# A change to a kernel

A Trainium2 kernel in raw Bass. Each change is traced through the code before it is run; then its result is given, and at the end why.

## The inputs

From the reference program:

~~~python
kernel_name = 'mk_xattn_ffn_d4_seqx_r8_3d7530'
~~~

The reference program's inputs, by name, type and shape:

~~~text
x: float32 [64, 64, 128]
ctx_1024: float32 [64, 64, 128]
L0_xattn_Wq: float32 [128, 128]
L0_xattn_bq: float32 [128]
L0_xattn_Wk: float32 [128, 128]
L0_xattn_bk: float32 [128]
L0_xattn_Wv: float32 [128, 128]
L0_xattn_bv: float32 [128]
L0_xattn_Wo: float32 [128, 128]
L0_xattn_bo: float32 [128]
L0_ffn_router_w: float32 [8, 128]
L0_ffn_expert_w1: float32 [8, 512, 128]
L0_ffn_expert_b1: float32 [8, 512]
L0_ffn_expert_w2: float32 [8, 128, 512]
L0_ffn_expert_b2: float32 [8, 128]
L1_xattn_Wq: float32 [128, 128]
L1_xattn_bq: float32 [128]
L1_xattn_Wk: float32 [128, 128]
L1_xattn_bk: float32 [128]
L1_xattn_Wv: float32 [128, 128]
L1_xattn_bv: float32 [128]
L1_xattn_Wo: float32 [128, 128]
L1_xattn_bo: float32 [128]
L1_ffn_router_w: float32 [16, 128]
L1_ffn_router_b: float32 [16]
L1_ffn_w1: float32 [16, 128, 512]
L1_ffn_b1: float32 [16, 512]
L1_ffn_w2: float32 [16, 512, 128]
L1_ffn_b2: float32 [16, 128]
L2_xattn_igate_w: float32 [8, 384]
L2_xattn_igate_b: float32 [8]
L2_xattn_fgate_w: float32 [8, 384]
L2_xattn_fgate_b: float32 [8]
L2_xattn_out_w: float32 [128]
L2_ffn_Wr: float32 [8, 128]
L2_ffn_W1: float32 [8, 128, 512]
L2_ffn_b1: float32 [8, 512]
L2_ffn_W2: float32 [8, 512, 128]
L2_ffn_b2: float32 [8, 128]
L2_ffn_fw1: float32 [128, 512]
L2_ffn_fb1: float32 [512]
L2_ffn_fw2: float32 [512, 128]
L2_ffn_fb2: float32 [128]
L3_xattn_Wq: float32 [128, 128]
L3_xattn_bq: float32 [128]
L3_xattn_Wk: float32 [128, 128]
L3_xattn_bk: float32 [128]
L3_xattn_Wv: float32 [128, 128]
L3_xattn_bv: float32 [128]
L3_xattn_Wo: float32 [128, 128]
L3_xattn_bo: float32 [128]
L3_ffn_w1: float32 [512, 128]
L3_ffn_conv_w: float32 [512, 1, 3]
L3_ffn_conv_b: float32 [512]
L3_ffn_w2: float32 [128, 512]
~~~

## The kernel

This version passes the check below. Parts that the changes do not touch are left out, as marked.

~~~python
import numpy as np
from contextlib import ExitStack
import concourse.bass as bass
from concourse import mybir
FP32 = mybir.dt.float32
BF16 = mybir.dt.bfloat16
I32 = mybir.dt.int32
U32 = mybir.dt.uint32
ALU = mybir.AluOpType
ACT = mybir.ActivationFunctionType
AX = mybir.AxisListType
B, S, C = 64, 64, 128
TOK = B * S
P = 128
TILES = TOK // P
GT = 4
GROUP = GT * P
NG = TILES // GT
PAIRS = GT
LN_EPS = 1e-5
FF = 512
FK = FF // P
MAX_E = 16
TOP_K = 2
SLOTS = (TOK * TOP_K // P + MAX_E + 2) * P
class Chain:
    def __init__(self, engine, sem, per=0):
        self.engine, self.sem, self.per, self.base, self.n = engine, sem, per, 0, 0
    def start(self, i):
        assert self.n in (0, self.per), (self.n, self.per)
        self.base, self.n = i * self.per, 0
    def done(self, instruction):
        self.n += 1
        instruction.then_inc(self.sem, 1)
    def sync(self):
        self.engine.wait_ge(self.sem, self.base + self.n)
    def step(self, instruction):
        self.done(instruction)
        self.sync()
class Kit:
    def __init__(self, nc, A, ctx):
        self.nc, self.A = nc, A
# ... lines 43 to 52 stand in the diff
        self.expert_out = nc.dram_tensor("expert_rows", (SLOTS, C), FP32, kind="Internal").ap()
        self.marks = ctx.enter_context(nc.semaphore("marks"))
        self.minus_half = sb("minus_half", [P, GT])
        self.ident = sb("identity", [P, P])
    def passed(self, engine):
        engine.sem_inc(self.marks, 1)
def scoped(nc, stack, tag):
    sb = lambda name, shape, dt=FP32: stack.enter_context(nc.sbuf_tensor(f"{tag}_{name}", shape, dt))
    ps = lambda name, shape, dt=FP32: stack.enter_context(nc.psum_tensor(f"{tag}_{name}", shape, dt))
    taken = []
    def clear():
        if taken:
            nc.clear_and_free_semaphores(taken)
            nc.all_engine_barrier()
    stack.callback(clear)
    def sem(name):
        taken.append(nc.alloc_semaphore(name=f"{tag}_{name}"))
        return taken[-1]
    return sb, ps, sem
LN_STEPS = 2 * GT
def layernorm(nc, v, chain, x_group, xn, stats, mv, var, var_ready, rstd, rstd_ready, turn, passed):
    for j in range(GT):
        chain.done(nc.vector.bn_stats(stats[:, j, :], x_group(j)))
    chain.sync()
    passed(v)
# ... lines 78 to 80 left out
    nc.vector.tensor_scalar(var[:, :], mv[:, :, 1], LN_EPS, None, ALU.add).then_inc(var_ready, 1)
    v.wait_ge(rstd_ready, turn + 1)
    for j in range(GT):
        ins = nc.vector.tensor_scalar(xn[:, j, :], x_group(j), mv[:, j, 0:1], rstd[:, j:j + 1], ALU.subtract, ALU.mult)
    return ins
def inverse_root(nc, pool, var, var_ready, rstd, rstd_ready, minus_half, turn):
    pool.wait_ge(var_ready, turn + 1)
    nc.gpsimd.tensor_tensor(rstd[:, :], var[:, :], minus_half[:, :], ALU.pow).then_inc(rstd_ready, 1)
def load_x(kit):
    nc, A = kit.nc, kit.A
    with ExitStack() as st:
        _, _, sem = scoped(nc, st, "load")
        loaded = sem("loaded")
        block = st.enter_context(nc.Block())
        @block.vector
        def _(v):
            nc.vector.memset(kit.minus_half[:, :], -0.5)
        @block.sync
        def _(sp):
            sp.dma_start(kit.X[:, :, :], A["x"].rearrange("(t p) c -> p t c", p=P)).then_inc(loaded, 16)
            sp.dma_start(kit.ident[:, :], A["ident"]).then_inc(loaded, 16)
            sp.wait_ge(loaded, 32)
def store_x(kit, out):
    nc = kit.nc
    with ExitStack() as st:
        _, _, sem = scoped(nc, st, "store")
        stored = sem("stored")
        block = st.enter_context(nc.Block())
        @block.sync
# ... lines 110 to 337 stand in the diff
        self.experts = routed + fallback
        most = TOK * TOP_K // P + self.experts - 1
        self.tiles = most + most % 2
MOES = {
    "L0_ffn": Moe(8, None, 0, "probs_sum"),
    "L1_ffn": Moe(16, -(-5 * TOK * TOP_K // (4 * 16)), 0, "kept_softmax"),
    "L2_ffn": Moe(8, int(1.25 * (TOK * TOP_K / 8)), 1, "probs_clip"),
}
def load_experts(kit, sp, tag):
    A, E = kit.A, MOES[tag].experts
    sp.dma_start(kit.W1[:, 0:E, :], A[f"{tag}_w1"]).then_inc(kit.experts_in, 16)
    sp.dma_start(kit.W2[:, 0:E, :, :], A[f"{tag}_w2"]).then_inc(kit.experts_in, 16)
    sp.dma_start(kit.B1[:, 0:E, :], A[f"{tag}_b1"]).then_inc(kit.experts_in, 16)
    sp.dma_start(kit.B2[:, 0:E, :], A[f"{tag}_b2"].unsqueeze(0).to_broadcast([P, E, C])).then_inc(kit.experts_in, 16)
    kit.experts_loaded += 64
def load_now(kit, tag):
    with ExitStack() as st:
        block = st.enter_context(kit.nc.Block())
        @block.sync
        def _(sp):
            load_experts(kit, sp, tag)
def moe(kit, tag):
# ... lines 360 to 365 stand in the diff
        r.logits = sb("logits", [P, TILES, MOES[tag].routed])
        r.gate = sb("gate", [P, TOP_K, TILES])
        r.slot_out = sb("slot_out", [P, TILES, TOP_K], I32)
        r.slot_back = sb("slot_back", [P, TILES, TOP_K], I32)
        r.tile_expert = sb("tile_expert", [1, MOES[tag].tiles], I32)
        load_now(kit, tag)
        router(kit, tag, r)
        plan(kit, tag, r)
        dispatch(kit, tag, r)
        run_experts(kit, tag, r)
        combine(kit, tag, r)
class Route:
    pass
def router(kit, tag, r):
    nc, A, m = kit.nc, kit.A, MOES[tag]
    E = m.routed
    with ExitStack() as st:
        sb, ps, sem = scoped(nc, st, tag + "_r")
        wr = sb("wr", [C, E])
        br = sb("br", [P, E])
        stats, mv, var, rstd = sb("stats", [P, GT, 6]), sb("mv", [P, GT, 2]), sb("var", [P, GT]), sb("rstd", [P, GT])
        xn, xnT = sb("xn", [P, GT, C]), sb("xnT", [C, GROUP])
        lg = sb("lg", [P, GT, E])
        top, top_i = sb("top", [P, GT, 8]), sb("top_i", [P, GT, 8], U32)
        p_x, p_l = ps("p_x", [P, GROUP]), ps("p_l", [P, 512])
        weights, var_ready, rstd_ready, xn_ready = sem("weights"), sem("var_ready"), sem("rstd_ready"), sem("xn_ready")
        xT_ps, xnT_ready, logits_ps, kept, dve = sem("xT_ps"), sem("xnT_ready"), sem("logits_ps"), sem("kept"), sem("dve")
        N_WEIGHTS = 32
        X = kit.X
        block = st.enter_context(nc.Block())
        @block.sync
        def _(sp):
            sp.dma_start(wr[:, :], A[f"{tag}_router_w"]).then_inc(weights, 16)
            sp.dma_start(br[:, :], A[f"{tag}_router_b"].rearrange("(a c) -> a c", a=1).to_broadcast([P, E])).then_inc(weights, 16)
        @block.gpsimd
        def _(pool):
            with pool.Fori(0, NG) as g:
                inverse_root(nc, pool, var, var_ready, rstd, rstd_ready, kit.minus_half, g)
        @block.tensor
        def _(pe):
            pe.wait_ge(weights, N_WEIGHTS)
            with pe.Fori(0, NG) as g:
                pe.wait_ge(xn_ready, g + 1)
                for j in range(GT):
                    ins = nc.tensor.transpose(p_x[:, j * P:(j + 1) * P], xn[:, j, :], kit.ident[:, :])
                ins.then_inc(xT_ps, 1)
                pe.wait_ge(xnT_ready, g + 1)
# ... lines 413 to 416 left out
        def _(act):
            with act.Fori(0, NG) as g:
                act.wait_ge(xT_ps, g + 1)
                nc.scalar.activation(xnT[:, :], p_x[:, :], ACT.Copy).then_inc(xnT_ready, 1)
                act.wait_ge(xn_ready, g + 1)
                nc.scalar.activation(kit.XN[:, bass.ds(g * GT, GT), :], xn[:, :, :], ACT.Copy).then_inc(kept, 1)
        @block.vector
        def _(v):
            c = Chain(v, dve, LN_STEPS + 2 * GT + 4)
            v.wait_ge(weights, N_WEIGHTS)
            with v.Fori(0, NG) as g:
                c.start(g)
                v.wait_ge(kept, g)
                layernorm(nc, v, c, lambda j: X[:, bass.ds(g * GT + j, 1), :].squeeze(1), xn, stats, mv, var, var_ready,
                          rstd, rstd_ready, g, kit.passed).then_inc(xn_ready, 1)
# ... lines 432 to 448 left out
def plan(kit, tag, r):
    nc, A, m = kit.nc, kit.A, MOES[tag]
    E, R, T = m.experts, m.routed, TILES
    with ExitStack() as st:
        sb, ps, sem = scoped(nc, st, tag + "_p")
# ... lines 454 to 460 left out
        open_, over = sb("open", [P, T]), sb("over", [P, T])
# ... lines 462 to 467 left out
        block = st.enter_context(nc.Block())
        ROUNDS = 1 if not m.fallback else E
        @block.sync
        def _(sp):
            sp.dma_start(earlier[:, :], A["earlier"]).then_inc(consts, 16)
            sp.dma_start(ones[:, :], A["ones"]).then_inc(consts, 16)
            sp.dma_start(iota[:, :], A["iota"].to_broadcast([P, 128])).then_inc(consts, 16)
        @block.scalar
        def _(act):
            act.wait_ge(exps, 1)
            nc.scalar.activation(ex[:, :, :], ex[:, :, :], ACT.Exp)
            nc.scalar.activation(pr[:, :, :], pr[:, :, :], ACT.Exp).then_inc(exps, 1)
        @block.tensor
        def _(pe):
            pe.wait_ge(consts, 48)
            for n in range(ROUNDS):
                pe.wait_ge(asked, n + 1)
                src = both[:, n, :] if m.fallback else both[:, :, :]
                width = T if m.fallback else E * T
                nc.tensor.matmul(p_in[:, 0:width], earlier[:, :], src, start=True, stop=True)
                nc.tensor.matmul(p_tot[:, 0:width], ones[:, :], src, start=True, stop=True).then_inc(counted, 1)
# ... lines 489 to 591 left out
def dispatch(kit, tag, r):
    nc = kit.nc
    with ExitStack() as st:
        sb, _, sem = scoped(nc, st, tag + "_d")
        rows, where = sb("rows", [P, GT, C]), sb("where", [P, GT, TOP_K], I32)
        staged = [sem(f"staged{j}") for j in range(GT)]
        sent = [sem(f"sent{j}") for j in range(GT)]
        block = st.enter_context(nc.Block())
        @block.vector
        def _(v):
            with v.Fori(0, NG) as g:
                for j in range(GT):
                    v.wait_ge(sent[j], 32 * g)
                    nc.vector.tensor_copy(rows[:, j, :], kit.XN[:, bass.ds(g * GT + j, 1), :].squeeze(1))
                    nc.vector.tensor_copy(where[:, j, :], r.slot_out[:, bass.ds(g * GT + j, 1), :].squeeze(1)).then_inc(staged[j], 1)
# ... lines 607 to 618 left out
def run_experts(kit, tag, r):
    nc, m = kit.nc, MOES[tag]
    T = m.tiles
    HALF = FF // 2
    with ExitStack() as st:
        sb, ps, sem = scoped(nc, st, tag + "_e")
        xin, xT = sb("xin", [P, 2, C]), sb("xT", [C, 2, P])
        w1 = [sb(f"w1_{i}", [C, FF]) for i in range(2)]
        b1 = sb("b1", [P, 2, FK])
        hT, y = [sb(f"hT{i}", [P, FK, P]) for i in range(2)], sb("y", [P, 2, C])
        p_x, p_h, p_y = ([ps(f"{n}{i}", [P, 512]) for i in range(2)] for n in ("p_x", "p_h", "p_y"))
        in_done, out_done = [sem(f"in_done{i}") for i in range(2)], [sem(f"out_done{i}") for i in range(2)]
        x_ps, xT_ready, w1a_ready, w1b_ready, b1_ready, h_ps, hb_ready, g_ready, y_ps, y_ready = (
            sem(n) for n in "x_ps xT_ready w1a_ready w1b_ready b1_ready h_ps hb_ready g_ready y_ps y_ready".split())
        experts = (kit.experts_in, kit.experts_loaded)
        block = st.enter_context(nc.Block())
        def expert(engine, i):
            return engine.value_load(r.tile_expert[0:1, bass.ds(i, 1)], min_val=0, max_val=m.experts - 1)
        def steps(engine, body):
# ... lines 638 to 643 left out
        def _(sp):
            def load(i, s, half, first):
                if not first:
                    sp.wait_ge(x_ps, i - 1)
                sp.dma_start(xin[:, s, :], kit.packed[bass.ds(i * P, P), :]).then_inc(in_done[s], 16)
            steps(sp, load)
# ... lines 650 to 696 left out
        def _(v):
            def rows(i, s, half, first):
# ... lines 699 to 734 left out
        def _(pe):
            def rows(i, s, half, first=False):
# ... lines 737 to 776 left out
def combine(kit, tag, r):
    nc = kit.nc
    with ExitStack() as st:
        sb, _, sem = scoped(nc, st, tag + "_c")
        rows, where = sb("rows", [P, GT, TOP_K, C]), sb("where", [P, GT, TOP_K], I32)
        staged, used, dve = sem("staged"), [sem(f"used{j}") for j in range(GT)], sem("dve")
        here = [sem(f"here{j}") for j in range(GT)]
        block = st.enter_context(nc.Block())
# ... lines 785 to 807 left out
def attention(kit, tag):
    nc, A = kit.nc, kit.A
    SCALE = C ** -0.5
    NB = GROUP // S
    with ExitStack() as st:
        sb, ps, sem = scoped(nc, st, tag)
        w = {n: sb(n, [C, C]) for n in ("Wq", "Wk", "Wv", "Wo")}
        bias = {n: sb(n, [C, 1]) for n in ("bq", "bk", "bv")}
        bo = sb("bo", [P, C])
        cT = sb("cT", [C, GROUP])
        stats, mv, var, rstd = sb("stats", [P, GT, 6]), sb("mv", [P, GT, 2]), sb("var", [P, GT]), sb("rstd", [P, GT])
        xn, xnT = sb("xn", [P, GT, C]), sb("xnT", [C, GROUP])
        QT, KT, V = sb("QT", [C, GROUP]), sb("KT", [C, GROUP]), sb("V", [S, NB, C])
        Pm, mx, su = sb("Pm", [P, PAIRS, S]), sb("mx", [P, PAIRS]), sb("su", [P, PAIRS])
        PT, aT = sb("PT", [S, GROUP]), sb("aT", [C, GROUP])
        p_x, p_q, p_k, p_s, p_t, p_a = (ps(n, [P, 512]) for n in ("p_x", "p_q", "p_k", "p_s", "p_t", "p_a"))
        p_v = ps("p_v", [P, 1024])
        weights, ctx_in, var_ready, rstd_ready = (sem(n) for n in ("weights", "ctx_in", "var_ready", "rstd_ready"))
        xn_ready, xT_ps, xnT_ready, q_ps, k_ps, v_ps = (sem(n) for n in ("xn_ready", "xT_ps", "xnT_ready", "q_ps", "k_ps", "v_ps"))
        qT_ready, kT_ready, v_ready, s_ps, d_ready, e_ready = (sem(n) for n in ("qT_ready", "kT_ready", "v_ready", "s_ps", "d_ready", "e_ready"))
        p_ready, t_ps, pT_ready, a_ps, a_ready, y_ps, bo_added, dve = (
            sem(n) for n in ("p_ready", "t_ps", "pT_ready", "a_ps", "a_ready", "y_ps", "bo_added", "dve"))
        N_WEIGHTS = 16 * 8
        X = kit.X
        block = st.enter_context(nc.Block())
        @block.sync
        def _(sp):
            for n in w:
                sp.dma_start(w[n][:, :], A[f"{tag}_{n}"]).then_inc(weights, 16)
            for n in bias:
                sp.dma_start(bias[n][:, :], A[f"{tag}_{n}"].rearrange("(c a) -> c a", a=1)).then_inc(weights, 16)
            sp.dma_start(bo[:, :], A[f"{tag}_bo"].rearrange("(a c) -> a c", a=1).to_broadcast([P, C])).then_inc(weights, 16)
            with sp.Fori(0, NG) as g:
                sp.wait_ge(v_ps, g)
                sp.dma_start(cT[:, :], A["ctxT"][:, bass.ds(g * GROUP, GROUP)]).then_inc(ctx_in, 16)
        @block.gpsimd
        def _(pool):
            pool.wait_ge(weights, N_WEIGHTS)
            with pool.Fori(0, NG) as g:
                xg = X[:, bass.ds(g * GT, GT), :]
                inverse_root(nc, pool, var, var_ready, rstd, rstd_ready, kit.minus_half, g)
                pool.wait_ge(xn_ready, g + 1)
                nc.gpsimd.tensor_tensor(xg, xg, bo[:, :].unsqueeze(1).to_broadcast([P, GT, C]), ALU.add).then_inc(bo_added, 1)
# ... lines 851 to 873 left out
                nc.vector.tensor_scalar(KT[:, :], p_k[:, :], bias["bk"][:, :], None, ALU.add).then_inc(kT_ready, 1)
# ... lines 875 to 883 left out
                nc.vector.scalar_tensor_tensor(aT[:, :], p_a[:, :], bias["bv"][:, :], xnT[:, :], ALU.add, ALU.add).then_inc(a_ready, 1)
# ... lines 885 to 893 left out
                nc.tensor.matmul(p_k[:, :], w["Wk"][:, :], cT[:, :], start=True, stop=True).then_inc(k_ps, 1)
                for b in range(NB):
                    ins = nc.tensor.matmul(p_v[0:S, b * C:(b + 1) * C], cT[:, b * S:(b + 1) * S], w["Wv"][:, :], start=True, stop=True)
# ... lines 897 to 902 left out
                nc.tensor.matmul(p_q[:, :], w["Wq"][:, :], xnT[:, :], start=True, stop=True).then_inc(q_ps, 1)
# ... lines 904 to 924 left out
                    ins = nc.tensor.matmul(p_x[:, j * C:(j + 1) * C], aT[:, j * P:(j + 1) * P], w["Wo"][:, :], start=True, stop=True)
                ins.then_inc(y_ps, 1)
def mlstm(kit, tag):
    nc, A = kit.nc, kit.A
    H, DH = 8, 16
    HH = H // 2
    NB = GROUP // S
    VW = 2 * 2 * DH + 2
# ... lines 933 to 935 left out
        sb, ps, sem = scoped(nc, st, tag)
# ... lines 937 to 939 left out
        head_mask, half_mask, fold = sb("head_mask", [P, HH]), sb("half_mask", [P, C]), sb("fold", [P, S])
# ... lines 941 to 944 left out
        cT, c2 = sb("cT", [C, GROUP]), sb("c2", [P, NB, C])
        stats, mv, var, rstd = sb("stats", [P, GT, 6]), sb("mv", [P, GT, 2]), sb("var", [P, GT]), sb("rstd", [P, GT])
        xn, xnT = sb("xn", [P, GT, C]), sb("xnT", [C, GROUP])
        QT = sb("QT", [C, NB, 2, S])
        Km = sb("Km", [C, 2, 2, HH, S])
        V2 = sb("V2", [P, NB, 2, VW])
# ... lines 951 to 962 left out
        minus_half = sb("minus_half", [P, PAIRS * 2 * HH])
        p_x, p_g, p_q, p_t, p_o = (ps(n, [P, 512]) for n in ("p_x", "p_g", "p_q", "p_t", "p_o"))
# ... lines 965 to 969 left out
        N_WEIGHTS = 16 * 12
        X = kit.X
        SET_UP = 16
        block = st.enter_context(nc.Block())
# ... lines 974 to 1181 left out
                def values(j):
                    pe.wait_ge(s_["c_ready"], PAIRS * g + j + 1)
                    if j >= 1:
                        pe.wait_ge(s_["cT_ready"], PAIRS * g + j)
                    for i in range(4):
                        ins = nc.tensor.transpose(p_t[:, i * P:(i + 1) * P], Cm[:, j % 2, i * P:(i + 1) * P], kit.ident[:, :])
                    ins.then_inc(s_["t_ps"], 1)
# ... lines 1189 to 1221 left out
    nc, A = kit.nc, kit.A
    TAPS = 3
    NB = 2
    ROUND = 1.5 * 2.0 ** 23
    with ExitStack() as st:
        sb, ps, sem = scoped(nc, st, tag)
        w1, w2 = sb("w1", [C, FF]), sb("w2", [P, FK, C])
# ... lines 1229 to 1233 left out
        stats, mv, var, rstd = sb("stats", [P, GT, 6]), sb("mv", [P, GT, 2]), sb("var", [P, GT]), sb("rstd", [P, GT])
        xn = sb("xn", [P, GT, C])
# ... lines 1236 to 1240 left out
        p_x, p_w = ps("p_x", [P, 512]), ps("p_w", [P, 512])
        p_h = [ps(f"p_h{i}", [P, FF]) for i in range(2)]
        p_t = [ps(f"p_t{i}", [P, 2 * FF], BF16) for i in range(2)]
        p_y = [ps(f"p_y{i}", [P, 512]) for i in range(2)]
        weights, set_up, w_ps, var_ready, rstd_ready = (sem(n) for n in ("weights", "set_up", "w_ps", "var_ready", "rstd_ready"))
        xn_ready, xT_ps, xT_ready, h_ps, hb_ready, s_ready, hq_ready, hT_ps, hT_ready, y_ps, y_done, dve = (
            sem(n) for n in "xn_ready xT_ps xT_ready h_ps hb_ready s_ready hq_ready hT_ps hT_ready y_ps y_done dve".split())
        N_WEIGHTS = 16 * 8
        X = kit.X
        block = st.enter_context(nc.Block())
        @block.sync
        def _(sp):
            for dst, src in ((w1[:, :], A[f"{tag}_w1"]), (w2[:, :, :], A[f"{tag}_w2"]), (ones[:, :], A["ones"])):
                sp.dma_start(dst, src).then_inc(weights, 16)
            for k in range(TAPS):
                sp.dma_start(taps[:, k, :], A[f"{tag}_conv_w"][k:k + 1, :].to_broadcast([P, FF])).then_inc(weights, 16)
            sp.dma_start(conv_b[:, :], A[f"{tag}_conv_b"].rearrange("(a c) -> a c", a=1).to_broadcast([P, FF])).then_inc(weights, 16)
            sp.dma_start(wq[:, 0:P], A["ident"]).then_inc(weights, 16)
        @block.gpsimd
        def _(pool):
            with pool.Fori(0, NG) as g:
                inverse_root(nc, pool, var, var_ready, rstd, rstd_ready, kit.minus_half, g)
# ... lines 1263 to 1390 left out
        sb, _, sem = scoped(nc, st, "clear")
        zeros = sb("zeros", [P, SLOTS // P * C // 2])
        zeroed, cleared = sem("zeroed"), sem("cleared")
        block = st.enter_context(nc.Block())
        @block.vector
        def _(v):
            nc.vector.memset(zeros[:, :], 0.0).then_inc(zeroed, 1)
        @block.sync
        def _(sp):
            sp.wait_ge(zeroed, 1)
            half = SLOTS // 2
            for h in range(2):
                sp.dma_start(kit.packed[h * half:(h + 1) * half, :].rearrange("(p n) c -> p (n c)", p=P), zeros[:, :]).then_inc(cleared, 16)
            sp.wait_ge(cleared, 32)
def build(nc, A, out, phases=range(8)):
    with ExitStack() as ctx:
        kit = Kit(nc, A, ctx)
        load_x(kit)
        clear_lists(kit)
        steps = [lambda: mha(kit, "L0_xattn"), lambda: moe(kit, "L0_ffn"), lambda: attention(kit, "L1_xattn"),
                 lambda: moe(kit, "L1_ffn"), lambda: mlstm(kit, "L2_xattn"), lambda: moe(kit, "L2_ffn"), lambda: mha(kit, "L3_xattn"),
                 lambda: quantised_ffn(kit, "L3_ffn")]
# ... lines 1413 to 1433 left out
    bias = lambda b: np.ascontiguousarray(b.reshape(-1, FK, P).transpose(2, 0, 1))
# ... lines 1435 to 1445 left out
    r["fold"] = np.tile(np.eye(S, dtype=np.float32), (2, 1))
# ... lines 1447 to 1468 left out
def kernel(**inputs):
# ... lines 1470 to 1472 left out
    arrays, A = {}, {}
    for name, a in arrays_for(inputs).items():
        arrays[f"in_{name}_dram"] = a
        A[name] = nc.dram_tensor(f"in_{name}_dram", a.shape, mybir.dt.from_np(a.dtype), kind="ExternalInput").ap()
# ... lines 1477 to 1480 left out
~~~

## The check

Each version is built for the chip and then run in the instruction-level simulator with its race detector on. The run must end, and the outputs must be finite and agree with the reference within bounds. A version can fail by a data race, a semaphore race, a deadlock, NaN or inf, wrong values, a read of memory that it has not written, or a refusal by the build. The simulator fills memory that was never written with NaN and refuses most reads of bytes that still belong to an earlier tile. The race detector takes semaphore waits and drains, with what follows from them, as order. Queue order serves between TensorE's matmuls and transposes, except in the row-tile case below; on another engine it does not order a compute instruction's write after an earlier compute instruction's read, whatever the distance. It also counts as data races, when nothing orders them, two engines on one PSUM bank and 32-partition quadrant, reads included; two matmuls from different row tiles of one tiling mode into one bank and quadrant; and two Pool instructions in which different Q7 cores both read or both write the same 16 partitions, the cores being counted from each operand's start partition. A wait on an engine's compute instruction covers its earlier compute instructions. Most reads of SBUF or PSUM bytes last written under another tensor's name are refused, padding included.

## Change 1, to the kernel above

~~~diff
--- before.py
+++ after.py
@@ -43,10 +43,6 @@
         sb = lambda name, shape, dt=FP32: ctx.enter_context(nc.sbuf_tensor(name, shape, dt))
         self.X = sb("residual", [P, TILES, C])
         self.XN = sb("normed", [P, TILES, C])
-        self.W1 = sb("expert_w1", [C, MAX_E, FF])
-        self.W2 = sb("expert_w2", [P, MAX_E, FK, C])
-        self.B1 = sb("expert_b1", [P, MAX_E, FK])
-        self.B2 = sb("expert_b2", [P, MAX_E, C])
         self.experts_in = ctx.enter_context(nc.semaphore("experts_in"))
         self.experts_loaded = 0
         self.packed = nc.dram_tensor("packed_rows", (SLOTS, C), FP32, kind="Internal").ap()
@@ -110,228 +106,320 @@
         def _(sp):
             sp.dma_start(out.rearrange("(t p) c -> p t c", p=P), kit.X[:, :, :]).then_inc(stored, 16)
             sp.wait_ge(stored, 16)
+def pipelined(engine, steps, count, step, loop_from, loop_to):
+    assert (loop_to - loop_from) % 2 == 0
+    def plain(a, b):
+        for n in range(a, b):
+            step(n, n % 2, lambda i: 0 <= i < count, lambda i, k: i >= k)
+    plain(steps[0], loop_from)
+    with engine.Fori(0, (loop_to - loop_from) // 2) as m:
+        for u in range(2):
+            step(m * 2 + (loop_from + u), (loop_from + u) % 2, lambda i: True, lambda i, k: True)
+    plain(loop_to, steps[1])
 def mha(kit, tag):
-    nc, A = kit.nc, kit.A
+    nc = kit.nc
     H, DH = 16, C // 16
     HH = H // 2
-    SCALE = DH ** -0.5
     VW = 2 * 2 * DH + 2
     with ExitStack() as st:
-        sb, ps, sem = scoped(nc, st, tag)
-        w = {n: sb(n, [C, C]) for n in ("Wq", "Wk", "Wv", "Wo")}
-        bias = {n: sb(n, [C, 1]) for n in ("bq", "bk", "bv")}
+        sb, _, _ = scoped(nc, st, tag)
+        QT, KT = sb("QT", [C, TOK]), sb("KT", [C, TOK])
+        V2 = sb("V2", [P, TILES, 2 * HH // 2, VW])
+        mha_project(kit, tag, QT, KT, V2, DH, VW)
+        mha_attend(kit, tag, QT, KT, V2, H, DH, HH, VW)
+def mha_project(kit, tag, QT, KT, V2, DH, VW):
+    nc, A = kit.nc, kit.A
+    NB = GROUP // S
+    with ExitStack() as st:
+        sb, ps, sem = scoped(nc, st, tag + "_p")
+        w = {n: sb(n, [C, C]) for n in ("Wq", "Wk", "Wv")}
+        bias = {n: sb(n, [C, 1]) for n in ("bq", "bk")}
         bo = sb("bo", [P, C])
-        head_mask = sb("head_mask", [P, HH])
         half_mask = sb("half_mask", [P, C])
-        cT = sb("cT", [C, GROUP // S, 2, S])
+        cT = [sb(f"cT{i}", [C, NB, 2, S]) for i in range(2)]
         stats, mv, var, rstd = sb("stats", [P, GT, 6]), sb("mv", [P, GT, 2]), sb("var", [P, GT]), sb("rstd", [P, GT])
-        xn, xnT = sb("xn", [P, GT, C]), sb("xnT", [C, GROUP])
-        QT, KT = sb("QT", [C, GROUP // S, 2, S]), sb("KT", [C, GROUP])
-        fold = sb("fold", [P, S])
-        Km = sb("Km", [C, 2, 2, HH, S])
-        V2 = sb("V2", [P, PAIRS, 2 * HH // 2, VW])
-        Pm = sb("Pm", [P, 2, H * S])
-        mx = sb("mx", [P, 2, H])
-        PT = sb("PT", [P, H * S])
-        rs = sb("rs", [P, 2, H])
-        O = sb("O", [P, PAIRS, 2, 2, C // 2])
-        OT = sb("OT", [C, GROUP])
-        p_misc = ps("p_misc", [P, GROUP])
-        p_s = [ps(f"p_s{i}", [P, H * S]) for i in range(2)]
-        p_t = [ps(f"p_t{i}", [P, H * S // 2]) for i in range(2)]
-        p_o = ps("p_o", [P, 512])
-        weights, ctx_in = sem("weights"), sem("ctx_in")
-        xn_ready, xT_ps, xnT_ready = sem("xn_ready"), sem("xT_ps"), sem("xnT_ready")
-        q_ps, k_ps, v_ps = sem("q_ps"), sem("k_ps"), sem("v_ps")
-        qT_ready, kT_ready, v_ready, km_ready = sem("qT_ready"), sem("kT_ready"), sem("v_ready"), sem("km_ready")
-        s_ps, d_ready, p_ready, t_ps, pT_ready = sem("s_ps"), sem("d_ready"), sem("p_ready"), sem("t_ps"), sem("pT_ready")
-        o_ps, o_ready, oT_ps, oT_ready, y_ps = sem("o_ps"), sem("o_ready"), sem("oT_ps"), sem("oT_ready"), sem("y_ps")
-        var_ready, rstd_ready = sem("var_ready"), sem("rstd_ready")
-        bo_added, ones_set, dve = sem("bo_added"), sem("ones_set"), sem("dve")
+        xn, xnT = [sb(f"xn{i}", [P, GT, C]) for i in range(2)], [sb(f"xnT{i}", [C, GROUP]) for i in range(2)]
+        p_x, p_k, p_q = ps("p_x", [P, 512]), ps("p_k", [P, 512]), ps("p_q", [P, 512])
+        p_v = [ps(f"p_v{i}", [P, 512]) for i in range(2)]
+        wkv_in, rest_in = sem("wkv_in"), sem("rest_in")
+        ctx_in = [sem(f"ctx_in{i}") for i in range(2)]
+        var_ready, rstd_ready, xn_ready, xT_ps, xnT_ready, q_ps, k_ps, v_ps, qT_ready, kT_ready, v_ready, dve, ones_set, bo_added = (
+            sem(n) for n in "var_ready rstd_ready xn_ready xT_ps xnT_ready q_ps k_ps v_ps qT_ready kT_ready v_ready dve ones_set bo_added".split())
         X = kit.X
         block = st.enter_context(nc.Block())
+        span = (-1, NG + 1)
+        def run(engine, step):
+            pipelined(engine, span, NG, step, 2, NG - 2)
         @block.sync
         def _(sp):
-            for n in w:
-                sp.dma_start(w[n][:, :], A[f"{tag}_{n}"]).then_inc(weights, 16)
-            for n in bias:
-                sp.dma_start(bias[n][:, :], A[f"{tag}_{n}"].rearrange("(c a) -> c a", a=1)).then_inc(weights, 16)
-            sp.dma_start(bo[:, :], A[f"{tag}_bo"].rearrange("(a c) -> a c", a=1).to_broadcast([P, C])).then_inc(weights, 16)
-            sp.dma_start(head_mask[:, :], A["head_mask"]).then_inc(weights, 16)
-            sp.dma_start(half_mask[:, :], A["half_mask8"]).then_inc(weights, 16)
-            sp.dma_start(fold[:, :], A["fold"]).then_inc(weights, 16)
-            with sp.Fori(0, NG) as g:
-                sp.wait_ge(v_ps, 2 * g)
-                for twice in range(2):
-                    sp.dma_start(cT[:, :, twice, :],
-                                 A["ctxT"][:, bass.ds(g * GROUP, GROUP)].rearrange("c (b s) -> c b s", s=S)).then_inc(ctx_in, 16)
-        N_WEIGHTS = 16 * 11
+            for n in ("Wk", "Wv"):
+                sp.dma_start(w[n][:, :], A[f"{tag}_{n}"]).then_inc(wkv_in, 16)
+            def step(n, s, live, after):
+                if live(n + 1):
+                    if after(n + 1, 2):
+                        sp.wait_ge(v_ps, 2 * n)
+                    for twice in range(2):
+                        sp.dma_start(cT[1 - s][:, :, twice, :], A["ctxT"][:, bass.ds((n + 1) * GROUP, GROUP)].rearrange(
+                            "c (b s) -> c b s", s=S)).then_inc(ctx_in[1 - s], 16)
+            run(sp, step)
         @block.gpsimd
         def _(pool):
-            pool.wait_ge(weights, N_WEIGHTS)
-            with pool.Fori(0, NG) as g:
-                xg = X[:, bass.ds(g * GT, GT), :]
-                inverse_root(nc, pool, var, var_ready, rstd, rstd_ready, kit.minus_half, g)
-                pool.wait_ge(xn_ready, g + 1)
-                nc.gpsimd.tensor_tensor(xg, xg, bo[:, :].unsqueeze(1).to_broadcast([P, GT, C]), ALU.add).then_inc(bo_added, 1)
-                pool.wait_ge(kT_ready, g + 1)
-                for j in range(PAIRS):
-                    if j >= 2:
-                        pool.wait_ge(s_ps, PAIRS * g + j - 1)
-                    kt = KT[:, j * P:(j + 1) * P].rearrange("c (b s) -> c b s", s=S)
-                    for b in range(2):
-                        ins = nc.gpsimd.tensor_tensor(
-                            Km[:, j % 2, b], kt[:, b].unsqueeze(1).to_broadcast([P, HH, S]),
-                            head_mask[:, :].unsqueeze(2).to_broadcast([P, HH, S]), ALU.mult)
-                    ins.then_inc(km_ready, 1)
+            pool.wait_ge(rest_in, 16 * 5)
+            def step(n, s, live, after):
+                if live(n):
+                    xg = X[:, bass.ds(n * GT, GT), :]
+                    inverse_root(nc, pool, var, var_ready, rstd, rstd_ready, kit.minus_half, n)
+                    pool.wait_ge(xn_ready, n + 1)
+                    nc.gpsimd.tensor_tensor(xg, xg, bo[:, :].unsqueeze(1).to_broadcast([P, GT, C]), ALU.add).then_inc(bo_added, 1)
+            run(pool, step)
         @block.scalar
         def _(act):
-            act.wait_ge(weights, N_WEIGHTS)
-            act.wait_ge(ones_set, 5)
-            with act.Fori(0, NG) as g:
-                act.wait_ge(xT_ps, g + 1)
-                nc.scalar.activation(xnT[:, :], p_misc[:, :], ACT.Copy).then_inc(xnT_ready, 1)
-                act.wait_ge(q_ps, g + 1)
-                for h in range(2):
-                    rows = slice(64 * h, 64 * h + 64)
-                    ins = nc.scalar.activation(QT[rows, :, h, :], p_s[0][rows, 0:512].rearrange("c (b s) -> c b s", s=S),
-                                               ACT.Identity, bias=bias["bq"][rows, :])
-                ins.then_inc(qT_ready, 1)
-                def evacuate(j):
-                    act.wait_ge(o_ps, PAIRS * g + j)
-                    for h in range(2):
-                        act.wait_ge(t_ps, 2 * PAIRS * g + 2 * j + h + 1)
-                        nc.scalar.activation(PT[:, h * 512:(h + 1) * 512], p_t[h][:, :], ACT.Copy).then_inc(pT_ready, 1)
-                for j in range(PAIRS):
-                    act.wait_ge(d_ready, PAIRS * g + j + 1)
-                    nc.scalar.activation(Pm[:, j % 2, :], Pm[:, j % 2, :], ACT.Exp, scale=SCALE).then_inc(p_ready, 1)
-                    if j >= 1:
-                        evacuate(j - 1)
-                evacuate(PAIRS - 1)
-                act.wait_ge(oT_ps, g + 1)
-                nc.scalar.activation(OT[:, :], p_misc[:, :], ACT.Identity, bias=bias["bv"][:, :]).then_inc(oT_ready, 1)
+            act.dma_start(half_mask[:, :], A["half_mask8"]).then_inc(rest_in, 16)
+            for n in bias:
+                act.dma_start(bias[n][:, :], A[f"{tag}_{n}"].rearrange("(c a) -> c a", a=1)).then_inc(rest_in, 16)
+            act.dma_start(w["Wq"][:, :], A[f"{tag}_Wq"]).then_inc(rest_in, 16)
+            act.dma_start(bo[:, :], A[f"{tag}_bo"].rearrange("(a c) -> a c", a=1).to_broadcast([P, C])).then_inc(rest_in, 16)
+            act.wait_ge(rest_in, 16 * 5)
+            def step(n, s, live, after):
+                if live(n + 1):
+                    act.wait_ge(k_ps, n + 2)
+                    nc.scalar.activation(KT[:, bass.ds((n + 1) * GROUP, GROUP)], p_k[:, :], ACT.Identity, bias=bias["bk"][:, :]).then_inc(kT_ready, 1)
+                if live(n - 1):
+                    act.wait_ge(q_ps, n)
+                    nc.scalar.activation(QT[:, bass.ds((n - 1) * GROUP, GROUP)], p_q[:, :], ACT.Identity, bias=bias["bq"][:, :]).then_inc(qT_ready, 1)
+                if live(n):
+                    act.wait_ge(xT_ps, n + 1)
+                    nc.scalar.activation(xnT[s][:, :], p_x[:, :], ACT.Copy).then_inc(xnT_ready, 1)
+            run(act, step)
         @block.vector
         def _(v):
-            c = Chain(v, dve, LN_STEPS + 2 * PAIRS + 1)
             nc.vector.memset(V2[:, :, :, 4 * DH:VW], 0.0).then_inc(ones_set, 1)
             v.wait_ge(ones_set, 1)
             nc.vector.memset(V2[0:S, :, :, 4 * DH:4 * DH + 1], 1.0).then_inc(ones_set, 1)
             nc.vector.memset(V2[S:P, :, :, 4 * DH + 1:VW], 1.0).then_inc(ones_set, 1)
-            nc.vector.memset(QT[:, :, :, :], 0.0).then_inc(ones_set, 1)
-            nc.vector.memset(O[:, :, :, :, :], 0.0).then_inc(ones_set, 1)
-            v.wait_ge(ones_set, 5)
-            v.wait_ge(weights, N_WEIGHTS)
-            with v.Fori(0, NG) as g:
-                c.start(g)
-                layernorm(nc, v, c, lambda j: X[:, bass.ds(g * GT + j, 1), :].squeeze(1), xn, stats, mv, var, var_ready,
-                          rstd, rstd_ready, g, kit.passed).then_inc(xn_ready, 1)
-                v.wait_ge(k_ps, g + 1)
-                nc.vector.tensor_scalar(KT[:, :], p_s[0][:, 512:1024], bias["bk"][:, :], None, ALU.add).then_inc(kT_ready, 1)
-                for j in range(PAIRS):
-                    v.wait_ge(v_ps, 2 * g + j // 2 + 1)
-                    hm = half_mask[:, :].rearrange("p (f i c) -> p i f c", f=2, c=2 * DH)
-                    for b in range(2):
-                        vin = p_s[1][:, 256 * j + C * b:256 * j + C * b + C].rearrange("p (f i c) -> p i f c", f=2, c=2 * DH)
-                        vout = V2[:, j, 4 * b:4 * b + 4, 0:4 * DH].rearrange("p i (f c) -> p i f c", f=2)
-                        ins = nc.vector.tensor_tensor(vout, vin, hm, ALU.mult)
-                ins.then_inc(v_ready, 1)
-                def normalise(j):
-                    v.wait_ge(o_ps, PAIRS * g + j + 1)
-                    po = p_o[:, 0:H // 2 * VW].rearrange("p (h c) -> p h c", c=VW)
-                    r = rs[:, j % 2, :]
-                    c.step(nc.vector.reciprocal(r.rearrange("p (h c) -> p h c", c=2), po[:, :, 4 * DH:VW]))
-                    for f in range(2):
-                        q = slice(f * S, (f + 1) * S)
-                        ins = nc.vector.tensor_tensor(
-                            O[q, j, :, f, :].rearrange("p b (i a c) -> p b i a c", a=2, c=DH),
-                            po[q, :, f * 2 * DH:(f + 1) * 2 * DH].rearrange("p (b i) (a c) -> p b i a c", b=2, c=DH),
-                            r[q].rearrange("p (b i a) -> p b i a", b=2, a=2).unsqueeze(4).to_broadcast([S, 2, HH // 2, 2, DH]),
-                            ALU.mult)
-                    ins.then_inc(o_ready, 1)
-                for j in range(PAIRS):
-                    v.wait_ge(s_ps, PAIRS * g + j + 1)
-                    s3 = p_s[j % 2][:, :].rearrange("p (h k) -> p h k", k=S)
-                    c.step(nc.vector.tensor_reduce(mx[:, j % 2, :], s3, AX.X, ALU.max))
-                    nc.vector.tensor_tensor(Pm[:, j % 2, :].rearrange("p (h k) -> p h k", k=S), s3,
-                                            mx[:, j % 2, :].unsqueeze(2).to_broadcast([P, H, S]), ALU.subtract).then_inc(d_ready, 1)
-                    if j >= 1:
-                        normalise(j - 1)
-                normalise(PAIRS - 1)
-                v.wait_ge(y_ps, g + 1)
-                v.wait_ge(bo_added, g + 1)
-                xg = X[:, bass.ds(g * GT, GT), :]
-                c.done(nc.vector.tensor_tensor(xg, xg, p_misc[:, :].rearrange("p (t c) -> p t c", c=C), ALU.add))
-                c.sync()
+            v.wait_ge(rest_in, 16 * 5)
+            hm = half_mask[:, :].rearrange("p (f i c) -> p i f c", f=2, c=2 * DH)
+            def values(g):
+                for half in range(2):
+                    v.wait_ge(v_ps, 2 * g + half + 1)
+                    for b in range(4):
+                        vin = p_v[half][:, C * b:C * b + C].rearrange("p (f i c) -> p i f c", f=2, c=2 * DH)
+                        vout = V2[:, bass.ds(g * GT + 2 * half + b // 2, 1), 4 * (b % 2):4 * (b % 2) + 4, 0:4 * DH].squeeze(1)
+                        ins = nc.vector.tensor_tensor(vout.rearrange("p i (f c) -> p i f c", f=2), vin, hm, ALU.mult)
+                    ins.then_inc(v_ready, 1)
+            def step(n, s, live, after):
+                x = lambda j: X[:, bass.ds(n * GT + j, 1), :].squeeze(1)
+                if live(n):
+                    for j in range(GT):
+                        ins = nc.vector.bn_stats(stats[:, j, :], x(j))
+                    ins.then_inc(dve, 1)
+                    v.wait_ge(dve, 2 * n + 1)
+                    kit.passed(v)
+                    for j in range(GT):
+                        ins = nc.vector.bn_aggr(mv[:, j, :], stats[:, j, :])
+                    ins.then_inc(dve, 1)
+                    v.wait_ge(dve, 2 * n + 2)
+                    nc.vector.tensor_scalar(var[:, :], mv[:, :, 1], LN_EPS, None, ALU.add).then_inc(var_ready, 1)
+                if live(n + 1):
+                    values(n + 1)
+                if live(n):
+                    v.wait_ge(rstd_ready, n + 1)
+                    if after(n, 2):
+                        v.wait_ge(xT_ps, n - 1)
+                    for j in range(GT):
+                        ins = nc.vector.tensor_scalar(xn[s][:, j, :], x(j), mv[:, j, 0:1], rstd[:, j:j + 1], ALU.subtract, ALU.mult)
+                    ins.then_inc(xn_ready, 1)
+            run(v, step)
         @block.tensor
         def _(pe):
-            pe.wait_ge(weights, N_WEIGHTS)
-            pe.wait_ge(ones_set, 5)
-            with pe.Fori(0, NG) as g:
-                pe.wait_ge(xn_ready, g + 1)
-                for j in range(GT):
-                    ins = nc.tensor.transpose(p_misc[:, j * P:(j + 1) * P], xn[:, j, :], kit.ident[:, :])
-                ins.then_inc(xT_ps, 1)
-                pe.wait_ge(ctx_in, 32 * g + 32)
-                nc.tensor.matmul(p_s[0][:, 512:1024], w["Wk"][:, :], cT[:, :, 0, :], start=True, stop=True).then_inc(k_ps, 1)
-                for half in range(2):
-                    for b in range(4):
-                        ins = nc.tensor.matmul(p_s[1][:, half * 512 + b * C:half * 512 + (b + 1) * C],
-                                               cT[:, half * 4 + b], w["Wv"][:, :], start=True, stop=True)
-                    ins.then_inc(v_ps, 1)
-                pe.wait_ge(xnT_ready, g + 1)
-                nc.tensor.matmul(p_s[0][:, 0:512], w["Wq"][:, :], xnT[:, :], start=True, stop=True).then_inc(q_ps, 1)
-                def scores(j):
-                    if j == 0:
-                        pe.wait_ge(qT_ready, g + 1)
-                        pe.wait_ge(kT_ready, g + 1)
-                    elif j == 1:
-                        pe.wait_ge(v_ready, g + 1)
-                    else:
-                        pe.wait_ge(d_ready, PAIRS * g + j - 1)
-                    pe.wait_ge(km_ready, PAIRS * g + j + 1)
+            pe.wait_ge(wkv_in, 32)
+            def step(n, s, live, after):
+                if live(n + 1):
+                    pe.wait_ge(ctx_in[1 - s], 16 * (n + 1 - (1 - s)) + 32)
+                    if after(n + 1, 1):
+                        pe.wait_ge(kT_ready, n + 1)
+                    nc.tensor.matmul(p_k[:, :], w["Wk"][:, :], cT[1 - s][:, :, 0, :], start=True, stop=True).then_inc(k_ps, 1)
+                    for half in range(2):
+                        if after(n + 1, 1):
+                            pe.wait_ge(v_ready, 2 * n + half + 1)
+                        for b in range(4):
+                            ins = nc.tensor.matmul(p_v[half][:, b * C:(b + 1) * C], cT[1 - s][:, half * 4 + b], w["Wv"][:, :],
+                                                   start=True, stop=True)
+                        ins.then_inc(v_ps, 1)
+                if live(n - 1):
+                    if not after(n - 1, 1):
+                        pe.wait_ge(rest_in, 16 * 5)
+                    pe.wait_ge(xnT_ready, n)
+                    if after(n - 1, 1):
+                        pe.wait_ge(qT_ready, n - 1)
+                    nc.tensor.matmul(p_q[:, :], w["Wq"][:, :], xnT[1 - s][:, :], start=True, stop=True).then_inc(q_ps, 1)
+                if live(n):
+                    pe.wait_ge(xn_ready, n + 1)
+                    if after(n, 1):
+                        pe.wait_ge(xnT_ready, n)
+                    for j in range(GT):
+                        ins = nc.tensor.transpose(p_x[:, j * P:(j + 1) * P], xn[s][:, j, :], kit.ident[:, :])
+                    ins.then_inc(xT_ps, 1)
+            run(pe, step)
+def mha_attend(kit, tag, QT, KT, V2, H, DH, HH, VW):
+    nc, A = kit.nc, kit.A
+    SCALE = DH ** -0.5
+    with ExitStack() as st:
+        sb, ps, sem = scoped(nc, st, tag + "_a")
+        Wo, bv = sb("Wo", [C, C]), sb("bv", [C, 1])
+        head_mask, fold = sb("head_mask", [P, HH]), sb("fold", [P, S])
+        Qz = [sb(f"Qz{i}", [C, 2, 2, S]) for i in range(2)]
+        Km = [sb(f"Km{i}", [C, 2, HH, S]) for i in range(2)]
+        Pm = [sb(f"Pm{i}", [P, H * S]) for i in range(2)]
+        mx, rs = sb("mx", [P, 2, H]), sb("rs", [P, 2, H])
+        PT = sb("PT", [P, H * S])
+        O = [sb(f"O{i}", [P, 2, 2, C // 2]) for i in range(2)]
+        OT = sb("OT", [C, P])
+        p_s = [ps(f"p_s{i}", [P, H * S]) for i in range(2)]
+        p_t = [ps(f"p_t{i}", [P, H * S // 2]) for i in range(2)]
+        p_o, p_y = ps("p_o", [P, 512]), ps("p_y", [P, 512])
+        consts_in, zeros_set = sem("consts_in"), sem("zeros_set")
+        qz_ready, km_ready, s_ps, mx_ready, d_ready, p_ready, t_ps, pT_ready, o_ps, rs_ready, o_ready, oT_ps, oT_ready, y_ps, y_added = (
+            sem(n) for n in "qz_ready km_ready s_ps mx_ready d_ready p_ready t_ps pT_ready o_ps rs_ready o_ready oT_ps oT_ready y_ps y_added".split())
+        X = kit.X
+        block = st.enter_context(nc.Block())
+        pair = lambda j: bass.ds(j * P, P)
+        def run(engine, step):
+            pipelined(engine, (-3, TILES + 3), TILES, step, 6, TILES - 4)
+        @block.sync
+        def _(sp):
+            for dst, src in ((head_mask[:, :], A["head_mask"]), (fold[:, :], A["fold"]), (Wo[:, :], A[f"{tag}_Wo"]),
+                             (bv[:, :], A[f"{tag}_bv"].rearrange("(c a) -> c a", a=1))):
+                sp.dma_start(dst, src).then_inc(consts_in, 16)
+            sp.wait_ge(consts_in, 64)
+        @block.gpsimd
+        def _(pool):
+            pool.wait_ge(consts_in, 64)
+            def keys(j, s, after):
+                if after(j, 2):
+                    pool.wait_ge(s_ps, j - 1)
+                kt = KT[:, pair(j)].rearrange("c (b s) -> c b s", s=S)
+                for b in range(2):
+                    ins = nc.gpsimd.tensor_tensor(Km[s][:, b], kt[:, b].unsqueeze(1).to_broadcast([P, HH, S]),
+                                                  head_mask[:, :].unsqueeze(2).to_broadcast([P, HH, S]), ALU.mult)
+                ins.then_inc(km_ready, 1)
+            def step(n, s, live, after):
+                if live(n + 3):
+                    keys(n + 3, 1 - s, after)
+            run(pool, step)
+        @block.scalar
+        def _(act):
+            act.wait_ge(zeros_set, 4)
+            act.wait_ge(consts_in, 64)
+            def queries(j, s, after):
+                if after(j, 2):
+                    act.wait_ge(s_ps, j - 1)
+                for h in range(2):
+                    rows = slice(64 * h, 64 * h + 64)
+                    ins = nc.scalar.activation(Qz[s][rows, :, h, :], QT[rows, pair(j)].rearrange("c (b s) -> c b s", s=S), ACT.Copy)
+                ins.then_inc(qz_ready, 1)
+            def step(n, s, live, after):
+                if live(n + 3):
+                    queries(n + 3, 1 - s, after)
+                if live(n + 1):
+                    act.wait_ge(d_ready, n + 2)
+                    nc.scalar.activation(Pm[1 - s][:, :], Pm[1 - s][:, :], ACT.Exp, scale=SCALE).then_inc(p_ready, 1)
+                if live(n):
+                    if after(n, 1):
+                        act.wait_ge(o_ps, n)
+                    for h in range(2):
+                        act.wait_ge(t_ps, 2 * n + h + 1)
+                        nc.scalar.activation(PT[:, h * 512:(h + 1) * 512], p_t[h][:, :], ACT.Copy).then_inc(pT_ready, 1)
+                if live(n - 2):
+                    act.wait_ge(oT_ps, n - 1)
+                    nc.scalar.activation(OT[:, :], p_y[:, 0:P], ACT.Identity, bias=bv[:, :]).then_inc(oT_ready, 1)
+            run(act, step)
+        @block.vector
+        def _(v):
+            for i in range(2):
+                nc.vector.memset(Qz[i][:, :, :, :], 0.0).then_inc(zeros_set, 1)
+                nc.vector.memset(O[i][:, :, :, :], 0.0).then_inc(zeros_set, 1)
+            v.wait_ge(zeros_set, 4)
+            def subtract_max(j, s, after):
+                v.wait_ge(s_ps, j + 1)
+                s3 = p_s[s][:, :].rearrange("p (h k) -> p h k", k=S)
+                nc.vector.tensor_reduce(mx[:, s, :], s3, AX.X, ALU.max).then_inc(mx_ready, 1)
+                v.wait_ge(mx_ready, j + 1)
+                if after(j, 2):
+                    v.wait_ge(t_ps, 2 * j - 2)
+                nc.vector.tensor_tensor(Pm[s][:, :].rearrange("p (h k) -> p h k", k=S), s3,
+                                        mx[:, s, :].unsqueeze(2).to_broadcast([P, H, S]), ALU.subtract).then_inc(d_ready, 1)
+            def normalise(j, s, after):
+                v.wait_ge(o_ps, j + 1)
+                po = p_o[:, 0:H // 2 * VW].rearrange("p (h c) -> p h c", c=VW)
+                r = rs[:, s, :]
+                nc.vector.reciprocal(r.rearrange("p (h c) -> p h c", c=2), po[:, :, 4 * DH:VW]).then_inc(rs_ready, 1)
+                v.wait_ge(rs_ready, j + 1)
+                if after(j, 2):
+                    v.wait_ge(oT_ps, j - 1)
+                for f in range(2):
+                    q = slice(f * S, (f + 1) * S)
+                    ins = nc.vector.tensor_tensor(
+                        O[s][q, :, f, :].rearrange("p b (i a c) -> p b i a c", a=2, c=DH),
+                        po[q, :, f * 2 * DH:(f + 1) * 2 * DH].rearrange("p (b i) (a c) -> p b i a c", b=2, c=DH),
+                        r[q].rearrange("p (b i a) -> p b i a", b=2, a=2).unsqueeze(4).to_broadcast([S, 2, HH // 2, 2, DH]),
+                        ALU.mult)
+                ins.then_inc(o_ready, 1)
+            def step(n, s, live, after):
+                if live(n + 1):
+                    subtract_max(n + 1, 1 - s, after)
+                if live(n - 3):
+                    v.wait_ge(y_ps, n - 2)
+                    x = X[:, bass.ds(n - 3, 1), :].squeeze(1)
+                    nc.vector.tensor_tensor(x, x, p_y[:, P:P + C], ALU.add).then_inc(y_added, 1)
+                if live(n - 1):
+                    normalise(n - 1, 1 - s, after)
+            run(v, step)
+        @block.tensor
+        def _(pe):
+            pe.wait_ge(consts_in, 64)
+            pe.wait_ge(zeros_set, 4)
+            def step(n, s, live, after):
+                if live(n + 1):
+                    j, t = n + 1, 1 - s
+                    pe.wait_ge(qz_ready, j + 1)
+                    pe.wait_ge(km_ready, j + 1)
+                    if after(j, 2):
+                        pe.wait_ge(d_ready, j - 1)
                     for b in range(2):
-                        ins = nc.tensor.matmul(p_s[j % 2][:, b * 512:(b + 1) * 512], QT[:, 2 * j + b], Km[:, j % 2, b],
-                                               start=True, stop=True)
+                        ins = nc.tensor.matmul(p_s[t][:, b * 512:(b + 1) * 512], Qz[t][:, b], Km[t][:, b], start=True, stop=True)
                     ins.then_inc(s_ps, 1)
-                def values(j):
-                    pe.wait_ge(p_ready, PAIRS * g + j + 1)
+                if live(n - 3):
+                    pe.wait_ge(oT_ready, n - 2)
+                    nc.tensor.matmul(p_y[:, P:P + C], OT[:, :], Wo[:, :], start=True, stop=True).then_inc(y_ps, 1)
+                if live(n - 1):
+                    j = n - 1
+                    if after(j, 1):
+                        pe.wait_ge(o_ready, j)
                     for h in range(2):
-                        if j >= 1:
-                            pe.wait_ge(pT_ready, 2 * PAIRS * g + 2 * (j - 1) + h + 1)
+                        pe.wait_ge(pT_ready, 2 * j + h + 1)
+                        for i in range(4 * h, 4 * h + 4):
+                            ins = nc.tensor.matmul(p_o[:, i * VW:(i + 1) * VW], PT[:, i * P:(i + 1) * P],
+                                                   V2[:, bass.ds(j, 1), i, :].squeeze(1), start=True, stop=True)
+                    ins.then_inc(o_ps, 1)
+                if live(n):
+                    pe.wait_ge(p_ready, n + 1)
+                    for h in range(2):
+                        if after(n, 1):
+                            pe.wait_ge(pT_ready, 2 * n - 1 + h)
                         for i in range(4):
-                            ins = nc.tensor.transpose(p_t[h][:, i * P:(i + 1) * P],
-                                                      Pm[:, j % 2, (4 * h + i) * P:(4 * h + i + 1) * P], kit.ident[:, :])
+                            ins = nc.tensor.transpose(p_t[h][:, i * P:(i + 1) * P], Pm[s][:, (4 * h + i) * P:(4 * h + i + 1) * P],
+                                                      kit.ident[:, :])
                         ins.then_inc(t_ps, 1)
-                    pe.wait_ge(o_ready, PAIRS * g + j)
-                    if j == 0:
-                        pe.wait_ge(v_ready, g + 1)
-                    for h in range(2):
-                        pe.wait_ge(pT_ready, 2 * PAIRS * g + 2 * j + h + 1)
-                        for i in range(4 * h, 4 * h + 4):
-                            ins = nc.tensor.matmul(p_o[:, i * VW:(i + 1) * VW], PT[:, i * P:(i + 1) * P], V2[:, j, i, :],
-                                                   start=True, stop=True)
-                    ins.then_inc(o_ps, 1)
-                def back(j):
-                    pe.wait_ge(o_ready, PAIRS * g + j + 1)
+                if live(n - 2):
+                    j = n - 2
+                    pe.wait_ge(o_ready, j + 1)
+                    if after(j, 1):
+                        pe.wait_ge(y_added, j)
                     for b in range(2):
-                        ins = nc.tensor.matmul(p_misc[:, j * P + b * S:j * P + (b + 1) * S], O[:, j, b, :, :], fold[:, :],
-                                               start=True, stop=True)
-                    if j == PAIRS - 1:
-                        ins.then_inc(oT_ps, 1)
-                scores(0)
-                scores(1)
-                for j in range(PAIRS):
-                    values(j)
-                    if j + 2 < PAIRS:
-                        scores(j + 2)
-                    if j >= 1:
-                        back(j - 1)
-                back(PAIRS - 1)
-                pe.wait_ge(oT_ready, g + 1)
-                for j in range(GT):
-                    ins = nc.tensor.matmul(p_misc[:, j * C:(j + 1) * C], OT[:, j * P:(j + 1) * P], w["Wo"][:, :],
-                                           start=True, stop=True)
-                ins.then_inc(y_ps, 1)
+                        ins = nc.tensor.matmul(p_y[:, b * S:(b + 1) * S], O[s][:, b, :, :], fold[:, :], start=True, stop=True)
+                    ins.then_inc(oT_ps, 1)
+            run(pe, step)
 class Moe:
     def __init__(self, routed, cap, fallback, gates):
         self.routed, self.cap, self.fallback, self.gates = routed, cap, fallback, gates
@@ -360,6 +448,9 @@
     nc = kit.nc
     with ExitStack() as st:
         sb, _, _ = scoped(nc, st, tag)
+        E = MOES[tag].experts
+        kit.W1, kit.W2 = sb("w1", [C, E, FF]), sb("w2", [P, E, FK, C])
+        kit.B1, kit.B2 = sb("b1", [P, E, FK]), sb("b2", [P, E, C])
         r = Route()
         r.values = sb("values", [P, TILES, TOP_K])
         r.chosen = sb("chosen", [P, TILES, TOP_K])
~~~

### Trace

1. Hunks, in order.
 - Hunk 1 (Kit): the kernel-wide `W1`, `W2`, `B1`, `B2` go, freeing 72.25 KiB per partition.
 - Hunk 2: a helper `pipelined` is added, and `mha` splits into two blocks. `mha_project` fills whole-sequence `QT`, `KT`, `V2` (banks `p_x`, `p_k`, `p_q`, `p_v0`, `p_v1`). `mha_attend` uses `Qz`, `Km`, `Pm`, `O` in two slots, single `PT` and `OT`, and banks `p_s` (2x2), `p_t` (2), `p_o`, `p_y`. Both have new semaphores.
 - Hunk 3 (moe): the expert weights are allocated per MoE with `E` experts.

2. Space. `QT` and `KT` take 16 KiB each and `V2` takes 32*8*34*4 = 34 KiB. Kit keeps about 32.5 KiB. Project adds about 19 KiB (`cT` 8, `xn` 4, `xnT` 4, the rest small); attend adds less than 30 KiB. The total is near 130 KiB, far under about 208. PSUM: project 5 banks; attend 4+2+1+1 = 8, exactly all. The peak of a MoE is no larger than before (16 experts in L1, fewer elsewhere).

3. Loop numbers. Project: NG = 8, steps -1..8, loop 2..5, and `(6-2)%2` is 0. In the loop the lambdas say always live: n+1 reaches 6 and n-1 is at least 1, so this is true; `after(n,2)` at n=2 is true. Attend: steps -3..34, loop 6..27; n+3 reaches 30 and n-3 is at least 3, so true. Slots: `loop_from` is even in both, so u gives n%2. At n=-3, Python gives s=1, so keys(0) goes to slot 0. Last step n=34 handles y(31).

4. Project, context loads. Does `sp.wait_ge(v_ps, 2 * n)` protect `cT[1 - s]`? At n=1, group 2 overwrites group 0; v_ps reaches 2 after group 0's second value half, which follows its K matmul on PE. PE waits `16 * (n + 1 - (1 - s)) + 32`: group 0 needs 32, group 1 needs 32 on the other semaphore, group 2 needs 64, group 6 needs 128. Each slot's two DMAs are the only ones in flight on that semaphore, so the Trainium skill's DMA page warning about two in-flight DMAs sharing a count does not bite: only the full total is awaited. `rest_in` has five DMAs (half_mask, bk, bq, Wq, bo) and all waits are for 80; `wkv_in` is two, waited at 32.

5. Project, PSUM. K(n+1) waits `kT_ready, n + 1`, so Act has read group n. Values wait `2 * n + half + 1`, exactly group n's same half. Q(n-1) waits `qT_ready, n - 1`, which is group n-2's copy. Transposes(n) wait `xnT_ready, n`. Every bank has one reader engine, and readers wait on k_ps n+2, q_ps n, xT_ps n+1, v_ps 2(n+1)+half+1. No bank is touched by two engines unordered.

6. Project, layer norm on V. Queue order does not cover a write after an earlier read, so is `bn_aggr(mv)` at n safe from the xn instructions of n-1 that read `mv`? V waits `dve, 2 * n + 1`, met by bn_stats(n), which lies behind those instructions on V; the wait covers them. `stats` rewritten at n: V waited 2(n-1)+2 for the previous bn_aggr. `var`: V passed `rstd_ready` n before. `rstd`: Pool waits var_ready n+1, behind xn(n-1). `xn[s]` waits xT_ps n-1, transposes of n-2. `xnT[s]` is written after xT_ps n+1, and transposes(n) follow Q(n-1) and Q(n-2) on PE. Pool's `X` add waits xn_ready n+1, after the last V read of that group. These close.

7. Project, contents. Value block b of half goes to pair `2 * half + b // 2`, half `b % 2`; the old 256j+128b gives the same. `V2` ones columns: the zero memset is awaited before the ones. `QT` is written unsplit and split later into `Qz`. All 34 columns of all 32 tiles are written. Last increments such as `qT_ready` 8 are awaited by nobody before attend reads; is the block end enough? In the router, the last `kept` increment also has no waiter (V waits up to 7), and dispatch reads `kit.XN`; so the block boundary supplies that order.

8. Attend, PE order at step n: scores(n+1), y(n-3), values(n-1), transposes(n), back(n-2). The riskiest bank is `p_y`, holding back's columns 0:128 and y's 128:256, with Act and V reading. For j=5: back(5) at n=7 waits `y_added` 5, so V has read y(4). y(4) was preceded by `oT_ready` 5, so Act has read back(4). Act reads back(5) after oT_ps 6. PE's next write y(5) waits `oT_ready` 6, V reads after y_ps 6, and back(6) waits y_added 6. PE write, Act read, PE write, V read form one chain; no two engines overlap.

9. Other banks. `p_s[t]`: scores(j) wait d_ready j-1, the subtraction of j-2. `p_o`: values(j) wait o_ready j. `p_t[h]`: transposes(n) wait `2 * n - 1 + h`, which is the copy (n-1, h). Each is exact.

10. SBUF in attend.
 - `PT`: Act waits o_ps n, values(n-1) done.
 - `Pm[s]`: V waits t_ps 2j-2, both transpose halves of j-2, behind Act's exp.
 - `mx` slot: reduce(j) comes after s_ps j+1, and scores(j) waited d_ready j-1, so tt(j-2) finished.
 - `rs`: reciprocal(j) waits o_ps j+1, and values(j) waited o_ready j.
 - `O[s]`: oT_ps j-1 is back(j-2).
 - `OT`: Act waits oT_ps j+1, and back(j) follows y(j-1) on PE.
 - `Qz` and `Km`: s_ps j-1 is scores(j-2).
 - Memsets of `Qz` and `O` are awaited by V, Act and PE at 4.
 - Pool operands all start at partition 0 and lie in SBUF.

11. Deadlock. PE step n needs from Act only step n-1 work (oT(n-3), copy(n-1), exp(n)), from V step n-1 work, except `y_added` n-2, made in V step n. V reaches it after s_ps n+2 and y_ps n-2, both issued earlier in PE step n, and t_ps 2n from step n-1. Act step n needs d_ready n+2 from V step n's first action. At the start, scores(0) at n=-1 needs queries(0) and keys(0) of step -3. In project, transposes(n) need V step n, which needs v_ps from earlier in PE step n. No cycle.

12. Values and operands. `Qz[t][:, b]` is 128x(2,64), `Km[t][:, b]` 128x512, one bank each; the 34-wide value matmuls fill 272 columns of one bank. Halves at partition 64 match in `O`, `po` and `r`. back gives (f,c) by q, then bv, then Wo, then the tile's X rows; bo was added by Pool earlier.

13. MoE. `load_now` writes the new tensors before `run_experts`, whose experts semaphore is unchanged; `max_val=m.experts - 1` fits `E`. The weight readers are left out and cannot be judged.

14. Forecast: no fault found. The riskiest new access is the shared bank `p_y`, closed by `pe.wait_ge(y_added, j)` and `pe.wait_ge(oT_ready, n - 2)`. A pass is expected.

Verdict before the run: it passes the check (chance of passing: 88 in 100).

### Result

The version passed the check.

## Why change 1 passed

A near version failed with a data race:

~~~text
RaceCondition: Single-core race (core 0)
WRITE(L0_xattn_p_cT0) without proper synchronization with prior op WRITE(L0_xattn_p_cT0) that updates L0_xattn_p_ctx_in0 to 16, but this WRITE only waited on L0_xattn_p_ctx_in0 >= 0. Both are SDMA packets (numbered per (queue, engine) ring, over the whole run, in the order their producers registered them): prior is packets on HWDGE queue of SP (qSPDynamicHW) engines 0,1,2,3,4,5,6,7,8,9,10,11,12,13,14,15 (#6 on engine 0); current is packets on HWDGE queue of SP (qSPDynamicHW) engines 0,1,2,3,4,5,6,7,8,9,10,11,12,13,14,15 (#10 on engine 0): same ring (engine 0), but no packet from #6 up to (not  [cut]
[cut]
~~~

From that version to this one:

~~~diff
--- before.py
+++ after.py
@@ -158,5 +158,5 @@
                 if live(n + 1):
                     if after(n + 1, 2):
-                        sp.wait_ge(v_ps, 2 * n - 2)
+                        sp.wait_ge(v_ps, 2 * n)
                     for twice in range(2):
                         sp.dma_start(cT[1 - s][:, :, twice, :], A["ctxT"][:, bass.ds((n + 1) * GROUP, GROUP)].rearrange(
~~~

The place that could most easily break is the double-buffered context load. In `mha_project`, SP at step n writes group n+1 into `cT[1 - s]`, last holding group n-1.

The line that keeps it right is `sp.wait_ge(v_ps, 2 * n)`. Each group adds two to `v_ps`, so 2n means the value matmuls of groups 0 to n-1 are complete. Before those, PE passed `pe.wait_ge(ctx_in[1 - s], 16 * (n + 1 - (1 - s)) + 32)`, so both loads had landed. The K matmul is earlier on PE, whose matmuls complete in program order by the skill page.

The near version waited for `2 * n - 2`. At n=1 that is 0, so group 2 may be written into `cT0` while group 0's load is still in flight. The message names two writes of `L0_xattn_p_cT0`, the later having waited only on `L0_xattn_p_ctx_in0 >= 0`; the pair is likely group 0's first load and a load of group 2. At n=2 the near wait is 2, which covers group 0 but not group 1, whose slot is overwritten.

The rule is in the DMA skill page and agrees with the message: one ring does not order the writes of two DMAs; the full completion count does. PE's reads of the old slot are exposed too; the printed message shows only the write pair.

On a chip. No chip run of this version is shown, and a pass in the simulator leaves that open.

The trace in hindsight. The forecast was right. Step 4 decided it: at n=1 the wait is for 2, and group 0's readers and loads are finished by then. It names the line that the near version weakens, while step 14 ranks `p_y` as riskiest.

Step 11 is false where it says PE needs "from Act only step n-1 work": scores(n+1) wait for `qz_ready` n+2, which queries(n+1) give in Act step n-2. The same sentence is false for V, where it allows only step n-1 work besides `y_added`: scores(n+1) also wait for `d_ready` n, which the subtraction of n-1 gives in V step n-2. Both are earlier still, so no cycle follows.

Step 7 infers the block-end order from the router and dispatch; the pass settles it for the simulator. Step 13 rested on left-out weight readers; the pass settles that doubt too.

To carry over. When a load is double-buffered across a software pipeline, work out at the first reuse of a slot which group's last reader the wait counts. Queue order on the same DMA ring does not order the writes of two loads into the slot.
